# A change to a kernel

A Trainium2 kernel in raw Bass. Each change is traced through the code before it is run; then its result is given, and at the end why.

## The inputs

From the reference program:

~~~python
kernel_name = 'mk_xattn_ffn_d2_seqx_r4_d69b72'
~~~

The reference program's inputs, by name, type and shape:

~~~text
x: float32 [2, 512, 1024]
ctx_4096: float32 [2, 1024, 1024]
mask_SxS2_bk0: bool [512, 1024]
L0_xattn_w_q: float32 [1024, 1024]
L0_xattn_w_k: float32 [256, 1024]
L0_xattn_w_v: float32 [256, 1024]
L0_xattn_w_out: float32 [1024, 1024]
L0_ffn_W_base: float32 [1024, 1024]
L0_ffn_b_base: float32 [1024]
L0_ffn_enc0: float32 [32, 1024]
L0_ffn_enc1: float32 [8, 1024]
L0_ffn_coefs0: float32 [3, 1024, 32]
L0_ffn_coefs1: float32 [3, 1024, 8]
L0_ffn_mask0: bool [3, 1024, 32]
L0_ffn_mask1: bool [3, 1024, 8]
L1_xattn_x1_scale: float32 [1]
L1_xattn_x1_zp: float32 [1]
L1_xattn_x2_scale: float32 [1]
L1_xattn_x2_zp: float32 [1]
L1_ffn_W_res: float32 [16, 1024]
L1_ffn_W_pre: float32 [4, 1024]
L1_ffn_W_post: float32 [4, 1024]
L1_ffn_H_res_base: float32 [4, 4]
L1_ffn_H_pre_base: float32 [4]
L1_ffn_H_post_base: float32 [4]
L1_ffn_gate: float32 [1]
L1_ffn_W_branch: float32 [256, 256]
~~~

## The kernel

This version passes the check below. Parts that the changes do not touch are left out, as marked.

~~~python
from contextlib import ExitStack
import numpy as np
import concourse.bass as bass
import concourse.mybir as mybir
F32 = mybir.dt.float32
F32R = mybir.dt.float32r
BF16 = mybir.dt.bfloat16
U8 = mybir.dt.uint8
ALU = mybir.AluOpType
ACT = mybir.ActivationFunctionType
AX = mybir.AxisListType
ds = bass.ds
P = 128
B, S, D = 2, 512, 1024
S2 = 1024
TOK = B * S
# ... lines 17 to 20 left out
BG = B * GROUPS
KVT = GROUPS * DH // P
QT = S // P
NK = S2 // P
HALF = 512
MASKED = 3.3895313892515355e38
LN_EPS = 1e-5
QMIN, QMAX, QMID = 0.0, 255.0, 128.0
# ... lines 29 to 45 left out
class Handover:
    def __init__(self, nc, right, stack):
# ... lines 48 to 53 left out
        self.Vs = self.XTh[:, 6, 0:2 * NK * DH].bitcast(F32).rearrange("p (u k d) -> p u k d", u=2, k=NK)
# ... lines 55 to 60 left out
    def store_last(self, sp, KHd, KLd):
        rows, cols = slice((B * KVT - 1) * P, B * KVT * P), slice(HALF, S2)
        sp.dma_start(KHd[rows, cols], self.oh[:, 1, :].bitcast(F32)).then_inc(self.stored[1], 16)
        sp.dma_start(KLd[rows, cols], self.ol[:, 1, :].bitcast(F32)).then_inc(self.stored[1], 16)
# ... lines 65 to 74 left out
def stage_a(nc, ident, hand, x, ctx_in, ctxT, mask, w_q, w_k, w_v, quant, QHd, QLd, KHd, KLd, Vd, Q2d):
    with ExitStack() as stack:
        def sb(name, shape, dt=F32):
            return stack.enter_context(nc.sbuf_tensor(name, shape, dt))
        def sem(name):
            return stack.enter_context(nc.semaphore(name))
# ... lines 81 to 86 left out
        vst = [XS[:, r:r + 2, :].rearrange("p a n -> p (a n)").rearrange("p (g k d) -> p g k d", g=GROUPS, k=NK)
# ... lines 88 to 91 left out
        q2 = sb("a_q2", [P, 2, D], BF16)
# ... lines 93 to 100 left out
        psT = stack.enter_context(nc.psum_tensor("a_psT", [P, 2, KT, P], F32))
# ... lines 102 to 169 left out
        def _(sp):
# ... lines 171 to 174 left out
            def load_first_w(w, cols):
                src, r = weights(w)
                done = w_first[w] if cols is PART[0] else w_in[w]
                sp.dma_start(wst[:, w, cols], src[r * P:(r + 1) * P, cols]).then_inc(done, 16)
# ... lines 179 to 191 left out
            def store_q2(c):
                sp.wait_ge(q_step, c * 2 + 5)
                sp.dma_start(Q2d[c * P:(c + 1) * P, :], q2[:, c % 2, :]).then_inc(q2_stored[c % 2], 16)
            def store(m):
# ... lines 196 to 200 left out
                else:
                    b = int(m >= M_K1)
                    rows = slice(b * GROUPS * DH + r * P, b * GROUPS * DH + (r + 1) * P)
                    cols = slice(m % 2 * HALF, (m % 2 + 1) * HALF)
                    hi_dst, lo_dst = KHd[rows, cols], KLd[rows, cols]
# ... lines 206 to 268 left out
        def _(pe):
            def turn(src, s):
                for k in range(KT):
                    last = pe.transpose(psT[:, s % 2, k, :], src[:, k * P:(k + 1) * P], ident[:])
# ... lines 273 to 290 left out
            def product(m, mh, ml):
                w, cols = m // 2, slice(m % 2 * HALF, (m % 2 + 1) * HALF)
                pe.wait_ge(w_split, tile_parts(w))
                pe.wait_ge(mm_free, m + 1)
                for k in range(KT):
                    for a, b in ((WTh, mh), (WTh, ml), (WTl, mh)):
                        last = pe.matmul(psM[:, m % 4, :], a[:, w % 2, k, :], b[:, k, cols],
# ... lines 298 to 349 left out
        def _(act):
# ... lines 351 to 375 left out
            def tokens_hi(t):
                act.wait_ge(turned, t + 1)
                act.activation(XTh[:, :, t * P:(t + 1) * P], psT[:, t % 2, :, :], ACT.Copy).then_inc(x_hi, 1)
# ... lines 379 to 430 left out
        def _(dve):
# ... lines 432 to 449 left out
            def tokens_lo(t):
                dve.wait_ge(x_hi, t + 1)
                c = slice(t * P, (t + 1) * P)
                lo_part(XTl[:, :, c], XTh[:, :, c], psT[:, t % 2, :, :], x_split)
# ... lines 454 to 459 left out
            def norm_scales(t):
# ... lines 461 to 464 left out
                dve.scalar_tensor_tensor(out=nmr[:, c], in0=mv[:, t, 0:1], scalar=-1.0, in1=rstd[:, c],
                                         op0=ALU.mult, op1=ALU.mult).then_inc(scales_ready, 1)
            def store_lo(m):
                dve.wait_ge(mm_hi, store_index(m) + 1)
                dve.scalar_tensor_tensor(out=ol[:, m % 2, :], in0=psM[:, m % 4, :],
                                         scalar=inv_root if M_Q <= m < M_K1 else 1.0,
                                         in1=oh[:, m % 2, :].bitcast(F32), op0=ALU.mult,
# ... lines 472 to 479 left out
            def quantise(c):
# ... lines 481 to 486 left out
                dve.tensor_scalar(q2[:, u, :], qy[:, u, :], ROUND, -(ROUND + QMID), ALU.add, ALU.add
# ... lines 488 to 555 left out
        def _(pool):
            identity(pool, ident, setup)
            pool.memset(eps[:], LN_EPS).then_inc(setup, 1)
            for t in range(NT):
# ... lines 560 to 565 left out
                pool.tensor_scalar(xn[:, t % 2, :], XS[:, t, :], rstd[:, t:t + 1], nmr[:, t:t + 1],
                                   ALU.mult, ALU.add).then_inc(xn_ready, 1)
            pool.wait_ge(par_ready, 1)
            pool.wait_ge(v_stored, 16)
            for c in range(2 * NK):
                pool.wait_ge(q_in[c % 2], 16 * (c // 2 + 1))
                pool.wait_ge(q_step, c * 2 + 1)
                pool.tensor_scalar(qy[:, c % 2, :], cst[:, c % 2, :], qinv[:, 0:1], qs[:, 1:2], ALU.mult, ALU.add
                                   ).then_inc(q_scaled, 1)
class LastUnit:
    def __init__(self, stack, nc):
        def sem(name):
            return stack.enter_context(nc.semaphore(name))
# ... lines 579 to 585 left out
    def take(self, PT, Vs, rec, wide, sums, Os, AOs, psO, one):
        self.PT, self.Vs, self.rec, self.wide, self.sums, self.Os, self.AOs, self.psO, self.one = (
            PT, Vs, rec, wide, sums, Os, AOs, psO, one)
    def weigh(self, pe, kts):
        UQ = 2 * P
        pe.wait_ge(self.kept[kts[0] // (NK // 2)], BG * QT * HPG)
        for kt in kts:
            for h in range(HPG):
                last = pe.matmul(self.psO[h * DH:(h + 1) * DH, 1, UQ:2 * UQ], self.Vs[:, 1, kt, :],
                                 self.PT[:, 1, kt, h, :], start=(kt == 0), stop=(kt == NK - 1))
        if kts[-1] == NK - 1:
# ... lines 597 to 607 left out
    def reciprocals(self, dve):
        dve.reciprocal(self.rec[:, 1, :], self.sums[:, 1, :]).then_inc(self.rec_ready, 1)
    def spread_out(self, pool, u):
        n = QT * HPG
        pool.tensor_tensor(self.wide.rearrange("p t (h d) -> p (t h) d", d=DH),
                           self.rec[:, u, :].unsqueeze(2).to_broadcast([P, n, DH]),
                           self.one.unsqueeze(2).to_broadcast([P, n, DH]), ALU.mult).then_inc(self.rec_ready, 1)
# ... lines 615 to 617 left out
    def normalise(self, dve):
        dve.wait_ge(self.spread_done, BG)
        dve.wait_ge(self.stored[1], 16 * (BG // 2))
        dve.tensor_tensor(self.AOs[:, 1, :], self.psO[:, 1, :], self.Os[:], ALU.mult).then_inc(self.AO_ready, 1)
# ... lines 622 to 627 left out
def stage_b(nc, ident, hand, QHd, QLd, KHd, KLd, Vd, AOd, early, start_early_loads, end):
    with ExitStack() as stack:
        def sb(name, shape, dt=F32):
            return stack.enter_context(nc.sbuf_tensor(name, shape, dt))
        def sem(name):
            return stack.enter_context(nc.semaphore(name))
        STEPS = QT * HPG
        BODY = 2 * STEPS
        UNIT = 2 * HPG
        UQ = 2 * P
        assert UNIT == NK
        PR = 4
        PARTS = (slice(0, NK // 2), slice(NK // 2, NK))
        mins = sb("b_mins", [P, 4])
        sums = sb("b_sums", [P, 2, STEPS])
# ... lines 643 to 651 left out
        PT = sb("b_PT", [P, 2, NK, HPG, UQ])
        psS = stack.enter_context(nc.psum_tensor("b_psS", [P, 2, S2], F32))
        psT = stack.enter_context(nc.psum_tensor("b_psT", [P, NK, P], F32))
        psO = stack.enter_context(nc.psum_tensor("b_psO", [P, 2, S], F32))
        end.take(PT, Vs, rec, wide, sums, Os, AOs, psO, one)
# ... lines 657 to 671 left out
        def _(sp):
# ... lines 673 to 677 left out
            for u in range(2):
                sp.wait_ge(hand.stored[u], 32 * (KT + B * KVT))
                sp.wait_ge(hand.q2_stored[u], 16 * NK)
            sp.wait_ge(hand.v_stored, 16 * B)
# ... lines 682 to 694 left out
        def _(pe):
# ... lines 696 to 704 left out
            def weigh(it, k, first=False):
# ... lines 706 to 711 left out
                cols = slice(unit % 2 * UQ, (unit % 2 + 1) * UQ)
                for h in range(HPG):
                    last = pe.matmul(psO[h * DH:(h + 1) * DH, u, cols], Vs[:, u, kt, :], PT[:, unit % 2, kt, h, :],
                                     start=(kt == 0), stop=(kt == NK - 1))
                if kt == NK - 1:
# ... lines 717 to 723 left out
            def turn(it, k, first):
                pe.wait_ge(probs, it * BODY + (k + 1))
                for f in range(2):
                    if not (first and k == 0):
                        pe.wait_ge(kept[f], it * BODY + k)
                    for kt in range(NK)[PARTS[f]]:
                        last_t = pe.transpose(psT[:, kt, :], Pr[:, k % PR, kt * P:(kt + 1) * P], ident[:])
# ... lines 731 to 757 left out
        def _(act):
            def exponentials(it, k, first=False):
                if first and k == 1:
                    act.wait_ge(hand.v_stored, 16 * B)
# ... lines 762 to 769 left out
                act.activation(Pr[:, k % PR, :], Sc[:, k % 4, :], ACT.Exp, bias=mins[:, k % 4:k % 4 + 1], scale=-1.0,
                               accum_out=sums[:, u, j:j + 1]).then_inc(probs, 1)
            def keep(it, k, first=False):
# ... lines 773 to 776 left out
                act.copy(PT[:, (k // UNIT) % 2, PARTS[0], k % HPG, queries(k)], psT[:, PARTS[0], :]).then_inc(kept[0], 1)
# ... lines 778 to 799 left out
        def _(dve):
            def mask_min(it, k, first=False):
# ... lines 802 to 808 left out
                dve.tensor_tensor_reduce(out=Sc[:, k % 4, :], in0=psS[:, k % 2, :], in1=mbias[:, qt, :], scale=1.0,
                                         scalar=3.4e38, op0=ALU.add, op1=ALU.min,
                                         accum_out=mins[:, k % 4:k % 4 + 1]).then_inc(masked, 1)
            def keep(it, k, first=False):
# ... lines 813 to 816 left out
                dve.tensor_copy(PT[:, (k // UNIT) % 2, PARTS[1], k % HPG, queries(k)], psT[:, PARTS[1], :]
                                ).then_inc(kept[1], 1)
            def reciprocals(bg, u):
                dve.wait_ge(probs, (bg + 1) * STEPS)
                dve.reciprocal(rec[:, u, :], sums[:, u, :]).then_inc(rec_ready, 1)
            def normalise(bg, u, stores):
# ... lines 823 to 826 left out
                dve.tensor_tensor(AOs[:, u, :], psO[:, u, :], Os[:], ALU.mult).then_inc(AO_ready, 1)
# ... lines 828 to 842 left out
            dve.tensor_scalar(mbias[:, 0, HALF:], mk8[:, 0, HALF:], -MASKED, MASKED, ALU.mult, ALU.add
# ... lines 844 to 852 left out
        def _(pool):
            pool.wait_ge(hand.mask_in, 16)
            pool.tensor_scalar(mbias[:, 0, 0:HALF], mk8[:, 0, 0:HALF], -MASKED, MASKED, ALU.mult, ALU.add
                               ).then_inc(mbias_first, 1)
            for qt in range(1, QT):
                pool.tensor_scalar(mbias[:, qt, :], mk8[:, qt, :], -MASKED, MASKED, ALU.mult, ALU.add
                                   ).then_inc(gp_ready, 1)
            for u in range(2):
                pool.wait_ge(hand.stored[u], 32 * (KT + B * KVT))
# ... lines 862 to 890 left out
class QuantLoads:
    def __init__(self, nc, stack, right):
        self.WOh = right.enter_context(nc.sbuf_tensor("WOh", [P, KT, D], F32R, side="right"))
        self.q2 = self.WOh[:].bitcast(BF16).rearrange("p k (a n) -> p (k a) n", a=2)
        self.par = stack.enter_context(nc.sbuf_tensor("d_par", [P, 4], F32))
        self.par_in = stack.enter_context(nc.semaphore("d_par_in"))
        self.q2_in = [stack.enter_context(nc.semaphore(f"d_q2in{b}")) for b in range(B)]
    def start(self, sp, quant, Q2d):
        for i in range(4):
            sp.dma_start(self.par[:, i:i + 1], quant[i].partition_broadcast(P)).then_inc(self.par_in, 16)
        for b in range(B):
            rows = Q2d[b * S2:(b + 1) * S2, :].rearrange("(k p) n -> p k n", p=P)
            sp.dma_start(self.q2[:, b * NK:(b + 1) * NK, :], rows).then_inc(self.q2_in[b], 16)
class TailLoads:
    NL = STREAMS * STREAMS + 2 * STREAMS
    def __init__(self, nc, stack, at):
        def sb(name, shape, offset):
            return nc.alloc_sbuf_tensor_at(name, shape, F32, offset=at + offset)
        KB = 1024
        self.wn = sb("e_wn", [self.NL, D], 0)
        self.wb = sb("e_wb", [P, CH // P, CH], 4 * KB)
        self.base = sb("e_base", [P, self.NL], 6 * KB)
        self.gt = sb("e_gate", [P, 1], 6 * KB + 4 * self.NL)
        self.w_in = stack.enter_context(nc.semaphore("e_w_in"))
        self.par_in = stack.enter_context(nc.semaphore("e_par_in"))
    def start(self, sp, W_res, W_pre, W_post, H_res_base, H_pre_base, H_post_base, gate, W_branch):
        NR, NL, base = STREAMS * STREAMS, self.NL, self.base
        sp.dma_start(self.wn[0:NR, :], W_res).then_inc(self.w_in, 16)
        sp.dma_start(self.wn[NR:NR + STREAMS, :], W_pre).then_inc(self.w_in, 16)
        sp.dma_start(self.wn[NR + STREAMS:NL, :], W_post).then_inc(self.w_in, 16)
        sp.dma_start(self.wb[:], W_branch.rearrange("(k p) n -> p k n", p=P)).then_inc(self.par_in, 16)
        sp.dma_start(base[:, 0:NR], H_res_base.rearrange("i j -> (i j)").partition_broadcast(P)
                     ).then_inc(self.par_in, 16)
        sp.dma_start(base[:, NR:NR + STREAMS], H_pre_base.partition_broadcast(P)).then_inc(self.par_in, 16)
        sp.dma_start(base[:, NR + STREAMS:NL], H_post_base.partition_broadcast(P)).then_inc(self.par_in, 16)
        sp.dma_start(self.gt[:], gate.partition_broadcast(P)).then_inc(self.par_in, 16)
class Streams:
    def __init__(self, nc, stack):
        def sb(name, shape):
            return stack.enter_context(nc.sbuf_tensor(name, shape, F32))
        self.rstd, self.nmr, self.meansq = sb("rstd", [P, NT]), sb("nmr", [P, NT]), sb("meansq", [P, NT])
        self.rowterm = sb("rowterm", [P, NT])
        self.gate_exp = sb("gate_exp", [P, 1])
        self.LG = sb("logits", [P, NT, TailLoads.NL])
        self.XN = nc.alloc_sbuf_tensor_at("XN", [P, NT, D], F32, offset=nc.sbuf_base)
def stage_cd(nc, ident, XR, streams, right, early, late, tail_in, x, W_base, b_base, AOd, quant, Q2d, enc0, enc1, coefs0, coefs1, mask0,
            mask1, fourier, end, sems):
    with ExitStack() as stack:
        def sb(name, shape, dt=F32):
            return stack.enter_context(nc.sbuf_tensor(name, shape, dt))
        def sem(name):
            return stack.enter_context(nc.semaphore(name))
        def sb_right(name, shape):
            return stack.enter_context(nc.sbuf_tensor(name, shape, F32R, side="right"))
        rstd, nmr, meansq, rowterm, LG, XN = (streams.rstd, streams.nmr, streams.meansq, streams.rowterm, streams.LG,
                                              streams.XN)
        WOh, WOl = late.WOh, right.enter_context(nc.sbuf_tensor("WOl", [P, KT, D], F32R, side="right"))
        freed, KB = nc.sbuf_top, 1024
        colterm = nc.alloc_sbuf_tensor_at("d_colterm", [P, B, D], F32, offset=freed)
        y = nc.alloc_sbuf_tensor_at("d_y", [P, 2, D], F32, offset=freed + 8 * KB)
        q1 = nc.alloc_sbuf_tensor_at("d_q1", [P, 2, D], BF16, offset=freed + 16 * KB)
        q1T = nc.alloc_sbuf_tensor_at("d_q1T", [P, 2, KT, P], BF16, offset=freed + 20 * KB)
        tail = TailLoads(nc, sems, freed + 24 * KB)
        Lh, Ll = sb_right("c_Lh", [P, 2, KT, P]), sb_right("c_Ll", [P, 2, KT, P])
        WEh, WEl = sb("WEh", [P, KT, D], F32R), sb("WEl", [P, KT, D], F32R)
        top = nc.sbuf_base
        fr = nc.alloc_sbuf_tensor_at("c_fr", [P, KT, D], F32, offset=top - KT * D * 4)
# ... lines 958 to 964 stand in the diff
        st = sb("c_st", [P, 12])
        mv = sb("c_mv", [P, 2])
        sd = sb("c_sd", [P, 1])
        eps = sb("c_eps", [P, 1])
        NL = TailLoads.NL
        NR = STREAMS * STREAMS
        COLS = 4
        PAD = P // COLS
        LG_GROUPS = ((0, QT), (QT, NT - 2), (NT - 2, NT))
        xT = nc.alloc_sbuf_tensor_at("d_xT", [P, KT, S], F32, offset=top - 4 * D * 4)
        lt = nc.alloc_sbuf_tensor_at("d_lt", [P, TOK], F32, offset=top - 5 * D * 4)
        wT = sb("d_wT", [P, KT, PAD])
        q2, par, q2_in, par_in = late.q2, late.par, late.q2_in, late.par_in
        identb = sb("d_identb", [P, P], BF16)
        rowsum = sb("d_rowsum", [P, NT])
        inv1 = sb("d_inv1", [P, 1])
        s12 = sb("d_s12", [P, 1])
        dd = sb("d_dd", [P, 2])
        sd12 = sb("d_sd12", [P, 2])
        kdd = sb("d_kdd", [P, 1])
        qscale = sb("d_qscale", [P, NT])
        qbias = sb("d_qbias", [P, NT])
        moments = sb("d_moments", [P, NT, 2])
        sds = sb("d_sds", [P, NT])
# ... lines 989 to 994 stand in the diff
        c_shift = sb("d_c_shift", [P, NT])
        c_term = sb("d_c_term", [P, NT, NL])
        psM = stack.enter_context(nc.psum_tensor("c_psM", [P, 2, D], F32))
        psT = stack.enter_context(nc.psum_tensor("c_psT", [P, 1, KT, P], F32))
        psB32 = stack.enter_context(nc.psum_tensor("d_psB", [P, HALF], F32))
        psB = psB32[:].bitcast(BF16).rearrange("p (k n) -> p k n", k=KT)
        psL = stack.enter_context(nc.psum_tensor("d_psL", [P, HALF], F32))
        logits_ps = (psL[:], psL[:], psM[:, 1, 0:HALF])
        turned_ps = (psB32[:], psL[:], psM[:, 1, HALF:D])
        setup = sem("c_setup")
        low = sem("c_low")
        T_done = sem("c_Tdone")
        T_step = sem("c_Tstep")
        T_split = sem("c_Tsplit")
        stacks_in = sem("c_stacks")
        x_in = [sem("c_x_first"), sem("c_x_rest")]
        bias_in = sem("c_bias_in")
        low_in = sem("c_low_in")
        fr_in = sem("c_fr_in")
        wo_in, w_in, ao_in = early.wo_in, early.w_in, early.ao_in
        wo_hi = sem("c_wo_hi")
        wo_split = sem("c_wo_split")
        Et_ready = sem("c_Et")
        lowrank = sem("c_lowrank")
        w_added = sem("c_w_added")
        we_hi = sem("c_we_hi")
        we_split = sem("c_we_split")
        op_hi = sem("c_op_hi")
        op_split = sem("c_op_split")
        mm_done = sem("c_mm")
        added = sem("c_added")
        ln = sem("c_ln")
        std_ready = sem("c_std")
        norm_par = sem("c_normpar")
        waited = sem("c_waited")
        normed = sem("c_normed")
        xn_turned = sem("c_xnturned")
        biased = sem("c_biased")
        sum_operands = sem("d_sum_operands")
        quant_setup = sem("d_quant_setup")
        quant_par = sem("d_quant_par")
        summed = sem("d_summed")
        col_ready = sem("d_col")
        scaled = sem("d_scaled")
        clipped = sem("d_clipped")
        offset = sem("d_offset")
        q_turned = sem("d_turned")
        q_kept = sem("d_kept")
        corrected = sem("d_corrected")
        q_done = sem("d_mm")
        resid = sem("d_resid")
        q_stats = sem("d_stats")
        q_moments = sem("d_moments_ready")
        q_std = sem("d_std")
        q_inverse = sem("d_inverse")
# ... lines 1050 to 1078 left out
        def psX(t):
            return psM[:, 0, :].rearrange("p (k n) -> p k n", k=KT) if t == NT - 1 else psT[:, 0, :, :]
# ... lines 1081 to 1135 left out
        def _(pe):
            def turn(dst_slot, rows, done):
                for k in range(KT):
                    last = pe.transpose(psT[:, dst_slot, k, :], rows[:, k * P:(k + 1) * P], ident[:])
                last.then_inc(done, 1)
            def layer(n, u, w_hi, w_lo, count):
# ... lines 1142 to 1144 left out
                cols = slice(n * HALF, (n + 1) * HALF)
                for k in range(KT):
                    for i, (a, w) in enumerate(((Lh, w_hi), (Lh, w_lo), (Ll, w_hi))):
                        last = pe.matmul(psM[:, u, cols], a[:, u, k, :], w[:, k, cols],
# ... lines 1149 to 1151 left out
            def first_layer():
                for k in range(KT):
                    pe.wait_ge(wo_split, k + 2)
                    if k == FIRST:
                        pe.wait_ge(op_split, 1)
                    for i, (a, w) in enumerate(((Lh, WOh), (Lh, WOl), (Ll, WOh))):
                        for n in range(2):
                            cols = slice(n * HALF, (n + 1) * HALF)
                            last = pe.matmul(psM[:, 0, cols], a[:, 0, k, :], w[:, k, cols],
                                             start=(k == 0 and i == 0), stop=(k == KT - 1 and i == 2))
                    if k == SPREAD_AT:
                        end.spread(pe, ident)
                last.then_inc(mm_done, 1)
            def low_product():
                pe.wait_ge(fr_in, 16)
                pe.wait_ge(low, 5)
                for t in range(KT):
                    for n in range(2):
                        cols = slice(n * HALF, (n + 1) * HALF)
                        last = pe.matmul(psT[64 * n:64 * n + RANK, 0].rearrange("p k n -> p (k n)")[:, cols],
                                         ws[:, t, :], fr[:, t, cols], start=(t == 0), stop=(t == KT - 1))
                last.then_inc(T_done, 1)
            def update(t):
                pe.wait_ge(Et_ready, t + 1)
                pe.wait_ge(w_added, t)
                for n in range(2):
                    cols = slice(n * (KT // 2), (n + 1) * (KT // 2))
                    mm = pe.matmul(psT[:, 0, cols, :].rearrange("p k n -> p (k n)"), Et[:, t % 2, :],
                                   TS[:, n * HALF:(n + 1) * HALF], start=True, stop=True)
                mm.then_inc(lowrank, 1)
            end.weigh(pe, range(2, NK // 2))
            end.weigh(pe, range(NK // 2, NK))
            first_layer()
            for t in range(1, NT):
                layer(0, t % 2, WOh, WOl, t + 1)
                if t in MID:
                    update(MID[t])
                if t == LAST:
                    pe.wait_ge(normed, 1)
                    pe.wait_ge(w_added, NT)
                    turn(0, src[:, 0, :], xn_turned)
                layer(1, t % 2, WOh, WOl, t + 1)
                if t == T_TILE:
                    low_product()
                if t in END:
                    update(END[t])
            pe.wait_ge(we_split, NT)
            def ffn_body(j, last):
                for u in range(2):
                    t = j * 2 + u
                    if not (last and u == 1):
                        pe.wait_ge(normed, t + 2)
                        pe.wait_ge(op_split, t + (NT + 1))
                        turn(0, src[:, 1 - u, :], xn_turned)
                    for n in range(2):
# ... lines 1207 to 1218 stand in the diff
                pe.wait_ge(offset, t + 1)
                if t >= 1:
                    pe.wait_ge(q_kept, t)
                for k in range(KT):
                    last = pe.transpose(psB[:, k, :], q1[:, t % 2, k * P:(k + 1) * P], identb[:])
                last.then_inc(q_turned, 1)
            def product_q(t):
                pe.wait_ge(q_kept, t + 1)
                if t < 2:
                    pe.wait_ge(added, 2 * NT + t + 1)
                else:
                    pe.wait_ge(resid, t - 1)
                for n in range(2):
                    cols = slice(n * HALF, (n + 1) * HALF)
                    for k in range(KT):
                        mm = pe.matmul(psM[:, t % 2, cols], q1T[:, t % 2, k, :], q2[:, t // QT * NK + k, cols],
                                       start=(k == 0), stop=(k == KT - 1))
                mm.then_inc(q_done, 1)
            def turn_weights():
                pe.wait_ge(tail.w_in, 48)
                pe.wait_ge(col_ready, B)
                for k in range(KT):
                    last = pe.transpose(psT[:, 0, k, 0:NL], tail.wn[:, k * P:(k + 1) * P], ident[0:NL, 0:NL])
                last.then_inc(w_turned, 1)
            def sum_weights():
                pe.wait_ge(w_kept, 4)
                pe.matmul(psL[:, 0:NL], ones32[:], wred[:], start=True, stop=True).then_inc(col_sums, 1)
            def turn_x(t):
                pe.wait_ge(resid, t + 1)
                if t == 0:
                    pe.wait_ge(w_kept, 4)
                elif t < NT - 1:
                    pe.wait_ge(x_kept, t)
                for k in range(KT):
                    last = pe.transpose(psX(t)[:, k, :], XR[:, t, k * P:(k + 1) * P], ident[:])
                last.then_inc(x_turned, 1)
            def logits(g):
                a, z = LG_GROUPS[g]
                pe.wait_ge(x_kept, z)
                if g == 0:
                    pe.wait_ge(col_sums, 2)
                elif g == 1:
                    pe.wait_ge(logits_kept, 1)
                elif g == 2:
                    pe.wait_ge(x_kept_low, 1)
                    pe.wait_ge(resid, NT)
                first = a % QT * P
                for i in range(KT // COLS):
                    for q in range(COLS):
                        k = q * (KT // COLS) + i
                        last = pe.matmul(logits_ps[g][q * PAD:(q + 1) * PAD, 0:(z - a) * P], wT[:, k, :],
                                         xT[:, k, first:first + (z - a) * P], start=(i == 0), stop=(i == KT // COLS - 1))
                last.then_inc(logits_mm, 1)
            def turn_logits(g):
                a, z = LG_GROUPS[g]
# ... lines 1274 to 1311 left out
        def _(act):
# ... lines 1313 to 1323 left out
            def norm_hi(u, count, mm_count):
                act.wait_ge(xn_turned, count)
                act.wait_ge(mm_done, mm_count)
                act.activation(Lh[:, u, :, :], psT[:, 0, :, :], ACT.Copy).then_inc(op_hi, 1)
# ... lines 1328 to 1347 left out
            for i in range(1, NT):
# ... lines 1349 to 1354 left out
                else:
                    act.wait_ge(T_done, 1)
                    for n in range(2):
                        cols = slice(n * HALF, (n + 1) * HALF)
                        act.activation(T32[:, cols], psT[64 * n:64 * n + RANK, 0].rearrange("p k n -> p (k n)")[:, cols],
# ... lines 1360 to 1379 left out
            def scale_y(t):
                act.wait_ge(quant_par, t + 1)
                if t >= 2:
                    act.wait_ge(offset, t - 1)
                act.activation(y[:, t % 2, :], XR[:, t, :], ACT.Relu, bias=qbias[:, t:t + 1], scale=qscale[:, t:t + 1]
                               ).then_inc(scaled, 1)
            def take_off(t):
# ... lines 1387 to 1389 left out
                act.activation(q1[:, t % 2, :], y[:, t % 2, :], ACT.Copy, bias=-(ROUND + QMID),
                               accum_out=rowsum[:, t:t + 1]).then_inc(offset, 1)
# ... lines 1392 to 1444 left out
        def _(dve):
# ... lines 1446 to 1450 left out
            def coefficients():
                dve.wait_ge(low_in, 16 * LOW_DMAS)
                dve.tensor_tensor(c0, c0, m0, ALU.mult)
                dve.tensor_tensor(c1, c1, m1, ALU.mult).then_inc(low, 1)
                dve.wait_ge(low, 1)
                for i, (c, r0, r1) in enumerate(((c0, 0, R0), (c1, R0, RANK))):
                    cv = c.rearrange("p e (t r) -> p e t r", t=KT)
                    dve.tensor_tensor(ws[:, :, r0:r1], cv[:, 0], cv[:, 1], ALU.add).then_inc(low, 1)
                    dve.wait_ge(low, 2 + 2 * i)
                    dve.tensor_tensor(ws[:, :, r0:r1], ws[:, :, r0:r1], cv[:, 2], ALU.add).then_inc(low, 1)
# ... lines 1461 to 1465 left out
            def norm_lo(u, count):
                lo_part(Ll[:, u, :, :], psT[:, 0, :, :], Lh[:, u, :, :], op_hi, count, op_split)
            def residual(t, u, tiles_before):
# ... lines 1469 to 1472 left out
                dve.tensor_tensor(row, row, psM[:, u, :], ALU.add).then_inc(added, 1)
# ... lines 1474 to 1483 left out
                dve.scalar_tensor_tensor(out=nmr[:, ds(t, 1)], in0=mv[:, 0:1], scalar=-1.0, in1=rstd[:, ds(t, 1)],
                                         op0=ALU.mult, op1=ALU.mult).then_inc(norm_par, 1)
                if tiles_before:
                    dve.tensor_tensor(qscale[:, ds(t, 1)], rstd[:, ds(t, 1)], inv1[:], ALU.mult)
                    dve.wait_ge(norm_par, t + (NT + 1))
                    dve.scalar_tensor_tensor(out=qbias[:, ds(t, 1)], in0=nmr[:, ds(t, 1)], scalar=inv1[:, 0:1],
                                             in1=par[:, 1:2], op0=ALU.mult, op1=ALU.add).then_inc(quant_par, 1)
            def encoder_columns(t):
                dve.tensor_copy(Et[:, t % 2, :], ES[:, t * P:(t + 1) * P].bitcast(F32)).then_inc(Et_ready, 1)
            def add_update(t):
# ... lines 1494 to 1496 left out
                dve.tensor_tensor(rows, psT[:, 0, :, :], rows, ALU.add).then_inc(w_added, 1)
# ... lines 1498 to 1500 left out
                lo_part(row_tile(WEl, t), wst[:, t % 2, :], row_tile(WEh, t), we_hi, t + 1, we_split)
            end.reciprocals(dve)
            lo_part(Ll[:, 0, 0:FIRST, :].rearrange("p k n -> p (k n)"), src[:, 0, 0:FIRST * P],
                    Lh[:, 0, 0:FIRST, :].rearrange("p k n -> p (k n)"), wo_hi, 1, wo_split)
            for k in range(KT):
                lo_part(WOl[:, k, :], XR[:, k, :], WOh[:, k, :], wo_hi, k + 2, wo_split)
                if k == FIRST - 1:
                    lo_part(Ll[:, 0, FIRST:, :].rearrange("p k n -> p (k n)"), src[:, 0, FIRST * P:],
                            Lh[:, 0, FIRST:, :].rearrange("p k n -> p (k n)"), op_hi, 1, op_split)
                if k == NORMALISE_AT:
                    end.normalise(dve)
            attention_lo(1)
            end.wait_stores(dve)
            coefficients()
            dve.wait_ge(x_in[0], 16)
            for i in range(1, NT):
                if i - 1 in END:
                    add_update(END[i - 1])
                if i == 2:
                    dve.wait_ge(x_in[1], 16)
                residual(i - 1, (i - 1) % 2, 0)
                if i == T_TILE + 1:
                    lo_part(lo_rows[0:RANK, 0, :], T32, hi_rows[0:RANK, 0, :], T_step, 3, T_split)
                if i + 1 < NT:
                    attention_lo(i + 1)
                if i - 1 in END:
                    weights_lo(END[i - 1])
                if i == T_TILE + 1:
                    dve.wait_ge(stacks_in, 16 * 6)
                    encoder_columns(0)
                    encoder_columns(1)
                if i in MID:
                    add_update(MID[i])
                    weights_lo(MID[i])
            def quant_parameters():
                dve.tensor_copy(identb[:], ident[:]).then_inc(quant_setup, 1)
                dve.wait_ge(par_in, 64)
                dve.reciprocal(inv1[:], par[:, 0:1]).then_inc(quant_setup, 1)
                dve.tensor_tensor(s12[:], par[:, 0:1], par[:, 2:3], ALU.mult).then_inc(quant_setup, 1)
                dve.tensor_scalar(dd[:], par[:, 1:4:2], -1.0, QMID, ALU.mult, ALU.add).then_inc(quant_setup, 1)
                dve.wait_ge(quant_setup, 4)
                dve.tensor_scalar(sd12[:], dd[:], s12[:, 0:1], None, ALU.mult).then_inc(quant_setup, 1)
                dve.wait_ge(quant_setup, 5)
                dve.tensor_scalar(kdd[:], sd12[:, 0:1], dd[:, 1:2], float(D), ALU.mult, ALU.mult).then_inc(quant_setup, 1)
                dve.wait_ge(quant_setup, 6)
            norm_lo(0, NT + 1)
            residual(LAST, LAST % 2, 0)
            quant_parameters()
            def ffn_body(j, last):
                for u in range(2):
                    t = j * 2 + u
                    if not (last and u == 1):
                        norm_lo(1 - u, t + (NT + 2))
                    if j > 0:
                        sum_parts(j - 1, u)
                    residual(t, u, NT)
# ... lines 1557 to 1564 stand in the diff
            def column_term(b):
                dve.wait_ge(summed, b + 1)
                dve.tensor_scalar(colterm[:, b, :], psT[:, 0, :, :].rearrange("p k n -> p (k n)"), sd12[:, 0:1],
                                  kdd[:, 0:1], ALU.mult, ALU.add).then_inc(col_ready, 1)
            def combine(t):
                row = XR[:, t, :]
                dve.wait_ge(corrected, t + 1)
                dve.wait_ge(q_done, t + 1)
                dve.scalar_tensor_tensor(out=row, in0=psM[:, t % 2, :], scalar=s12[:, 0:1], in1=row, op0=ALU.mult,
                                         op1=ALU.add).then_inc(resid, 1)
                dve.wait_ge(resid, t + 1)
                dve.bn_stats(st[:, 0:6], row[:, 0:HALF])
                dve.bn_stats(st[:, 6:12], row[:, HALF:D]).then_inc(q_stats, 1)
                dve.wait_ge(q_stats, t + 1)
                dve.bn_aggr(moments[:, t, :], st[:]).then_inc(q_moments, 1)
            def token_factors():
                dve.wait_ge(q_std, 1)
                dve.reciprocal(c_scale[:], rms[:]).then_inc(q_inverse, 1)
                dve.wait_ge(q_inverse, 1)
                dve.scalar_tensor_tensor(out=c_shift[:], in0=moments[:, :, 0], scalar=-1.0, in1=c_scale[:],
                                         op0=ALU.mult, op1=ALU.mult).then_inc(q_inverse, 1)
                dve.wait_ge(q_inverse, 2)
                dve.tensor_tensor(c_term[:], c_shift[:].unsqueeze(2).to_broadcast([P, NT, NL]),
                                  wsum[:].unsqueeze(1).to_broadcast([P, NT, NL]), ALU.mult).then_inc(q_inverse, 1)
                dve.wait_ge(q_inverse, 3)
                dve.wait_ge(quant_par, NT + 1)
                dve.tensor_tensor(c_term[:], c_term[:], tail.base[:].unsqueeze(1).to_broadcast([P, NT, NL]), ALU.add
                                  ).then_inc(q_inverse, 1)
            def norm_factors():
                dve.wait_ge(q_std, 2)
                dve.reciprocal(rstd[:], sds[:]).then_inc(q_inverse, 1)
                dve.wait_ge(q_inverse, 5)
                dve.scalar_tensor_tensor(out=nmr[:], in0=moments[:, :, 0], scalar=-1.0, in1=rstd[:],
                                         op0=ALU.mult, op1=ALU.mult)
            def place_logits(g, steps):
                a, z = LG_GROUPS[g]
                dve.wait_ge(logits_ready, steps)
                for t in range(a, z):
                    dve.scalar_tensor_tensor(out=LG[:, t, :], in0=LG[:, t, :], scalar=c_scale[:, t:t + 1],
                                             in1=c_term[:, t, :], op0=ALU.mult, op1=ALU.add)
            def sum_logits(g):
                a, z = LG_GROUPS[g]
                dve.wait_ge(logits_turned, g + 1)
                parts = turned_ps[g][:, 0:(z - a) * P].rearrange("p (q c n) -> p q n c", c=COLS, n=PAD)[:, :, 0:NL, :]
                dve.tensor_reduce(LG[:, a:z, :], parts, AX.X, ALU.add).then_inc(logits_ready, 1)
            for j in range(NT // 2 - 1):
                ffn_body(j, False)
            norm_lo(1, 2 * NT)
            for t in range(3):
                clip(t)
            residual(LAST - 1, 0, NT)
            column_term(0)
            column_term(1)
            residual(LAST, 1, NT)
            dve.memset(wT[:, :, NL:PAD], 0.0).then_inc(w_kept, 1)
            dve.wait_ge(w_turned, 1)
            dve.tensor_scalar(wT[:, :, 0:NR], psT[:, 0, :, 0:NR], 1.0 / SINK_TAU, None, ALU.mult).then_inc(w_kept, 1)
            dve.tensor_copy(wT[:, :, NR:NL], psT[:, 0, :, NR:NL]).then_inc(w_kept, 1)
            dve.wait_ge(w_kept, 3)
            dve.tensor_reduce(wred[:], wT[:, :, 0:NL].rearrange("p k n -> p n k"), AX.X, ALU.add).then_inc(w_kept, 1)
            clip(3)
            for t in range(NT):
                combine(t)
                if t + 4 < NT:
                    clip(t + 4)
                if t == 3:
                    dve.wait_ge(col_sums, 1)
                    dve.tensor_copy(wsum[:], psL[:, 0:NL]).then_inc(col_sums, 1)
            dve.wait_ge(x_turned, NT)
            dve.tensor_copy(xT[:, KT // 2:KT, slot(NT - 1)], psX(NT - 1)[:, KT // 2:KT, :]).then_inc(x_kept_low, 1)
            sum_logits(0)
            token_factors()
            dve.tensor_scalar(rowterm[:], rowsum[:], sd12[:, 1:2], None, ALU.mult)
            dve.wait_ge(q_inverse, 4)
            place_logits(0, 1)
            sum_logits(1)
            place_logits(1, 2)
            norm_factors()
            sum_logits(2)
            place_logits(2, 3)
        @block.gpsimd
        def _(pool):
            end.widen(pool)
            pool.wait_ge(end.weighed, BG * 2)
# ... lines 1649 to 1654 stand in the diff
                pool.wait_ge(normed, t + 1)
                pool.tensor_tensor(row, row, wst[:, 0, :], ALU.add).then_inc(biased, 1)
            for t in range(NT):
                pool.wait_ge(scaled, t + 1)
                pool.wait_ge(col_ready, t // QT + 1)
                if t >= NT - 2:
                    pool.wait_ge(added, 2 * NT + (t - NT + 3))
                if t >= 3:
                    pool.wait_ge(q_done, t - 1)
                pool.tensor_tensor(XR[:, t, :], XR[:, t, :], colterm[:, t // QT, :], ALU.add).then_inc(corrected, 1)
                if t == 2:
                    pool.wait_ge(tail.par_in, 80)
                    pool.tensor_scalar(tail.base[:, 0:NR], tail.base[:, 0:NR], 1.0 / SINK_TAU, None, ALU.mult
                                       ).then_inc(quant_par, 1)
        return tail
def stage_e(nc, ident, XR, streams, tail, out):
    with ExitStack() as stack:
        def sb(name, shape, dt=F32):
            return stack.enter_context(nc.sbuf_tensor(name, shape, dt))
        def sem(name):
            return stack.enter_context(nc.semaphore(name))
        NL = tail.NL
        NR = STREAMS * STREAMS
        PER_LOOP, LOOPS = 7, (1, 3, 3)
        assert 1 + PER_LOOP * sum(LOOPS) == SINK_ITERS
        CHAINS = 2
        CHT = CH // P
        wb, base, gt, par_in = tail.wb, tail.base, tail.gt, tail.par_in
        LG, XN, rowterm, rstd, nmr = streams.LG, streams.XN, streams.rowterm, streams.rstd, streams.nmr
        sb("e_below", [P, NT, D])
        MIX = 2 * STREAMS
        gi = sb("e_gi", [P, STREAMS, STREAMS])
        lift = sb("e_lift", [P, 2])
        soft2 = sb("e_soft2", [P, NT, 2, 2])
        mx = sb("e_mx", [P, NT, 2])
        hp = sb("e_hp", [P, NT, 2 * STREAMS])
        sums = sb("e_sums", [P, 2 * NT + 1])
        hinv = sb("e_hinv", [P, 2 * NT + 1])
        hs = sums[:, 0:2 * NT].rearrange("p (t g n) -> p t g n", g=2, n=1)
        gp = hinv[:, 2 * NT:2 * NT + 1]
        Z = sb("e_Z", [P, NT, STREAMS, STREAMS])
        zx = sb("e_zx", [P, NT, STREAMS])
        zc = sb("e_zc", [P, NT, STREAMS])
        E0 = sb("e_E0", [P, NT, STREAMS, STREAMS])
        M = sb("e_M", [P, NT, STREAMS, STREAMS])
        MT = sb("e_MT", [P, NT, STREAMS, STREAMS])
        T = sb("e_T", [P, NT, STREAMS, STREAMS])
        ra = sb("e_ra", [P, NT, STREAMS])
        cb = sb("e_cb", [P, NT, STREAMS])
        H = sb("e_H", [P, NT, NR])
        xpT = sb("e_xpT", [P, 2, CHT, P])
        yp = sb("e_yp", [P, 2, D])
        dp = sb("e_dp", [P, 2, STREAMS, P])
        dg = sb("e_dg", [P, 2, STREAMS, 2, P])
        psT = stack.enter_context(nc.psum_tensor("e_psT", [P, 2, KT, P], F32))
# ... lines 1710 to 1713 left out
        psZ = [psT[:, t // 2, t % 2 * 4:t % 2 * 4 + 4, :].rearrange("p k n -> p (k n)") for t in range(4)] + \
# ... lines 1715 to 1737 left out
        def psD(u):
            return psT[:, u, :, :].rearrange("p k n -> p (k n)")
# ... lines 1740 to 1863 left out
        def _(dve):
# ... lines 1865 to 1869 left out
            dve.tensor_reduce(zx[:], Zl, AX.X, ALU.max).then_inc(lg, 1)
# ... lines 1871 to 1874 left out
            dve.tensor_reduce(zc[:], Z[:].rearrange(by_col), AX.X, ALU.max).then_inc(lg, 1)
# ... lines 1876 to 1879 left out
            dve.tensor_reduce(zx[:], E0[:], AX.X, ALU.add).then_inc(lg, 1)
            dve.wait_ge(lg, 5)
            dve.reciprocal(ra[:], zx[:]).then_inc(lg, 1)
            dve.tensor_reduce(mx[:], LG[:, :, NR:NL].rearrange("p t (g n) -> p t g n", g=2), AX.X, ALU.max
# ... lines 1884 to 1888 left out
            def times(n, axis, factor, out, src):
                for c, g in groups:
                    f = factor[:, g, :].unsqueeze(axis).to_broadcast([P, g.stop - g.start, STREAMS, STREAMS])
                    dve.wait_ge(chain, n + c)
                    dve.tensor_tensor(out[:, g], src[:, g], f, ALU.mult).then_inc(chain, 1)
            def inverse_sum(n, out):
                for c, g in groups:
                    dve.wait_ge(chain, n + c)
                    dve.tensor_reduce(zx[:, g, :], T[:, g], AX.X, ALU.add).then_inc(chain, 1)
# ... lines 1898 to 1920 left out
            dve.reciprocal(hinv[:], sums[:]).then_inc(lg, 1)
            iterations(LOOPS[1], n)
            times(n, 3, ra, M, M)
            for c, g in groups:
                dve.wait_ge(chain, n + CHAINS + c)
                dve.tensor_scalar(cb[:, g, :], cb[:, g, :], float(np.exp(LIFT)), None, ALU.mult).then_inc(chain, 1)
# ... lines 1927 to 1941 left out
            dve.scalar_tensor_tensor(out=Hv, in0=Tf, scalar=gp,
                                     in1=gi[:].rearrange("p i j -> p (i j)").unsqueeze(1).to_broadcast([P, NT, NR]),
                                     op0=ALU.mult, op1=ALU.add).then_inc(sink, 1)
            dve.wait_ge(sink, LOOPS[2] + 1)
            def mix(t):
                dve.wait_ge(post_added, t + 1)
                rows = STREAMS - pe_rows(t)
                for n in range(STREAMS):
                    for i in range(rows):
# ... lines 1951 to 1954 left out
                        dve.scalar_tensor_tensor(out=r, in0=XN[:, t, n * CH:(n + 1) * CH], scalar=H[:, t, ij:ij + 1],
                                                 in1=r, op0=ALU.mult, op1=ALU.add).then_inc(mixed, 1)
# ... lines 1957 to 1959 left out
        def _(pool):
# ... lines 1961 to 1968 left out
            pool.tensor_scalar(sums[:, 2 * NT:2 * NT + 1], streams.gate_exp[:], 1.0, None, ALU.add
# ... lines 1970 to 1972 left out
            pool.tensor_tensor(soft2[:], hv[:, :, :, 0:2], hv[:, :, :, 2:4], ALU.add).then_inc(soft_step, 1)
            pool.wait_ge(soft_step, 2)
            pool.tensor_tensor(hs, soft2[:, :, :, 0:1], soft2[:, :, :, 1:2], ALU.add).then_inc(soft_step, 1)
            pool.wait_ge(lg, 8)
            pool.tensor_tensor(hv, hv, over_streams(hinv[:, 0:2 * NT].rearrange("p (t g) -> p t g", g=2)), ALU.mult).then_inc(soft_step, 1)
# ... lines 1978 to 1981 left out
            pool.tensor_scalar(gt[:], gp, -1.0, 1.0, ALU.mult, ALU.add).then_inc(gate_step, 1)
            pool.wait_ge(gate_step, 2)
            pool.wait_ge(setup, 4)
            pool.tensor_scalar(gi[:], gi[:], gt[:, 0:1], None, ALU.mult).then_inc(gate_step, 1)
# ... lines 1986 to 1997 left out
def feature_tiles(ctx):
    return ctx.reshape(B, S2, KT, P).transpose(0, 2, 3, 1).reshape(-1, S2)
def program(nc, x, ctx_in, ctxT, mask, w_q, w_k, w_v, w_out, W_base, b_base, enc0, enc1, coefs0, coefs1, mask0, mask1,
# ... lines 2001 to 2005 left out
    Vd = scratch("Vd", [BG, P, NK * DH], F32)
    Q2d = scratch("Q2d", [B * S2, D], BF16)
# ... lines 2008 to 2024 left out
def kernel(**inputs):
# ... lines 2026 to 2051 left out
    return result.results[0]["out_0"].reshape(B, S, D)
~~~

## The check

Each version is built for the chip and then run in the instruction-level simulator with its race detector on. The run must end, and the outputs must be finite and agree with the reference within bounds. A version can fail by a data race, a semaphore race, a deadlock, NaN or inf, wrong values, a read of memory that it has not written, or a refusal by the build. The simulator fills memory that was never written with NaN and refuses most reads of bytes that still belong to an earlier tile. The race detector takes semaphore waits and drains, with what follows from them, as order. Queue order serves between TensorE's matmuls and transposes, except in the row-tile case below; on another engine it does not order a compute instruction's write after an earlier compute instruction's read, whatever the distance. It also counts as data races, when nothing orders them, two engines on one PSUM bank and 32-partition quadrant, reads included; two matmuls from different row tiles of one tiling mode into one bank and quadrant; and two Pool instructions in which different Q7 cores both read or both write the same 16 partitions, the cores being counted from each operand's start partition. A wait on an engine's compute instruction covers its earlier compute instructions. Most reads of SBUF or PSUM bytes last written under another tensor's name are refused, padding included.

## Change 1, to the kernel above

~~~diff
--- before.py
+++ after.py
@@ -958,7 +958,7 @@
         lowr = nc.alloc_sbuf_tensor_at("c_lowr", [P, 4, D], F32, offset=top - (KT + 4) * D * 4)
         src = early.src
         wst = early.wst
-        qsum = nc.alloc_sbuf_tensor_at("d_qsum", [P, B, D], F32, offset=nc.sbuf_base)
+        qsum = nc.alloc_sbuf_tensor_at("d_qsum", [P, B, D], F32R, offset=nc.sbuf_base)
         TS = sb("c_TS", [3 * RANK, D], F32R)
         ES = sb("c_ES", [3 * RANK, D], F32R)
         Et = sb("c_Et", [3 * RANK, 2, P], F32R)
@@ -989,6 +989,7 @@
         rms = sb("d_rms", [P, NT])
         rms_eps = sb("d_rms_eps", [P, 1])
         ones32 = sb("d_ones32", [P, P])
+        ones_r = sb("d_ones_r", [P, P], F32R)
         wred = sb("d_wred", [P, NL])
         wsum = sb("d_wsum", [P, NL])
         c_scale = sb("d_c_scale", [P, NT])
@@ -1207,12 +1208,12 @@
                         layer(n, u, WEh, WEl, t + (NT + 1))
             def column_sums(b):
                 pe.wait_ge(q2_in[b], 16)
-                pe.wait_ge(sum_operands, 2 * (b + 1) + 1)
+                pe.wait_ge(sum_operands, 2 * (b + 1) + 2)
                 pe.wait_ge(op_split, 2 * NT)
                 pe.wait_ge(col_ready, b)
                 for n in range(2):
                     cols = slice(n * HALF, (n + 1) * HALF)
-                    last = pe.matmul(psT[:, 0, :, :].rearrange("p k n -> p (k n)")[:, cols], ones32[:],
+                    last = pe.matmul(psT[:, 0, :, :].rearrange("p k n -> p (k n)")[:, cols], ones_r[:],
                                      qsum[:, b, cols], start=True, stop=True)
                 last.then_inc(summed, 1)
             def turn_q(t):
@@ -1557,8 +1558,9 @@
             def sum_parts(b, n):
                 dve.wait_ge(q2_in[b], 16)
                 cols = slice(n * HALF, (n + 1) * HALF)
-                dve.tensor_reduce(qsum[:, b, cols], q2[:, b * NK:(b + 1) * NK, cols].rearrange("p k n -> p n k"), AX.X,
-                                  ALU.add).then_inc(sum_operands, 1)
+                with nc.allow_low_precision(reason="sums of NK integers of at most QMID are exact in this format"):
+                    dve.tensor_reduce(qsum[:, b, cols], q2[:, b * NK:(b + 1) * NK, cols].rearrange("p k n -> p n k"),
+                                      AX.X, ALU.add).then_inc(sum_operands, 1)
             def clip(t):
                 dve.wait_ge(scaled, t + 1)
                 dve.tensor_scalar(y[:, t % 2, :], y[:, t % 2, :], QMAX, ROUND, ALU.min, ALU.add).then_inc(clipped, 1)
@@ -1649,6 +1651,7 @@
             pool.memset(eps[:], LN_EPS).then_inc(setup, 1)
             pool.memset(rms_eps[:], RMS_EPS * LN_EPS)
             pool.memset(ones32[:], 1.0).then_inc(sum_operands, 1)
+            pool.tensor_scalar(ones_r[:], ones32[:], 1.0, None, ALU.mult).then_inc(sum_operands, 1)
             pool.wait_ge(bias_in, 16)
             with pool.Fori(0, NT) as t:
                 row = XR[:, ds(t, 1), :].rearrange("p a n -> p (a n)")
~~~

### Trace

1. The diff, hunk by hunk.
 - Hunk 1: `d_qsum` becomes F32R. Shape [P, B, D] and offset `nc.sbuf_base` stay.
 - Hunk 2: new SBUF tensor `d_ones_r` [P, P] F32R, 512 bytes per partition, after `d_ones32`.
 - Hunk 3: `column_sums` waits for `sum_operands` at `2 * (b + 1) + 2` instead of `+ 1`. Its stationary operand is `ones_r` instead of `ones32`. The output is still in `psT`.
 - Hunk 4: `sum_parts` is wrapped in `nc.allow_low_precision`. Its `tensor_reduce` has the same operands and increment.
 - Hunk 5: Pool gains `tensor_scalar(ones_r, ones32, 1.0, None, mult)`, which increments `sum_operands`.

2. Hunk 1, layout and legality. `qsum` takes B * D * 4 = 2 * 1024 * 4 = 8192 bytes from the base at its line. `TS` and `ES` follow at the same base, 4096 bytes each, so `qsum` covers exactly those two. F32R has the same 4-byte size, so the footprint is unchanged. Are all bytes that PE reads written under the name `d_qsum`? `sum_parts(b, n)` writes `qsum[:, b, cols]` for n = 0 and 1, 512 columns each, so each b has 1024 columns written. That covers everything read.

3. Hunk 1, numbers. `q2` holds `QMIN..QMAX` values less `QMID`, so magnitudes are at most 128. A sum over NK = 8 of them is at most 1024 in magnitude, an integer that needs few mantissa bits. Rounding to the reduced format loses nothing, and the ones are exact too. PSUM accumulates in fp32: 128 rows times 1024 is 131072, far below 2^24. Values stay right.

4. Hunk 2, space. Growth is 512 bytes per partition, and the full total cannot be formed because allocations are left out. Does the new tensor shift an overlay? `qsum`, `fr`, `lowr`, `xT` and `lt` are placed from `nc.sbuf_base` or `top`, values taken before `ones_r` is allocated, so none of them moves. `ones_r` lies above `TS`, `ES` and the other `sb` tensors, outside the 8192 bytes of `qsum`. No overlap is seen.

5. Hunk 3, the counts. Pool now contributes 2 increments to `sum_operands`, and DVE contributes 2 per b. With NT = 1024 / 128 = 8, `ffn_body` runs for j = 0, 1, 2. `sum_parts(j - 1, u)` runs at j = 1 (b = 0, two increments) and at j = 2 (b = 1, two increments). `column_sums(0)` waits for 4 = 2 + 2, and `column_sums(1)` for 6 = 2 + 4. Both are reachable, so no hang comes from here.

6. Can 4 be met by other increments, such as three of DVE and one of Pool? Pool issues both of its increments before its `Fori` loop, whose trips increment `biased`. DVE's first `sum_parts` comes after `residual(0, 0, NT)` and `residual(1, 1, NT)` of j = 0. PE's `turn` for those tiles waits for `normed`. Whether `residual` waits for `biased` is in lines left out (1469 to 1472), as it was for the earlier wait at 3. The same structure carries the two Pool increments as carried one: if a wait on a later Pool instruction precedes `sum_parts`, it covers both. Nothing printed shows the mixture becoming newly possible.

7. Hunk 3, the matmul. Both operands are F32R, as the `Lh` and `WOh` products are. Output columns per matmul are 512, one bank of fp32. `start=True, stop=True` is used on each of the two halves, which lie in different banks. The waits on `op_split` at 16 and on `col_ready` at b are unchanged, so the bank order against readers is as before. `ones_r` is read over [P, P], and Pool writes all of it under its own name. `sum_weights` still reads `ones32`, whose writer remains the Pool memset. PE reaches that matmul after `column_sums` has waited on Pool's later increment.

8. Hunk 4. The context manager covers a reduction whose output is now F32R, which is the case that a low-precision check concerns. No instruction, wait or increment is added or dropped by it. The operand slice and `AX.X` are the same.

9. Hunk 5, the neighbours on Pool:
 `pool.memset(ones32[:], 1.0).then_inc(sum_operands, 1)`
 `pool.tensor_scalar(ones_r[:], ones32[:], 1.0, None, ALU.mult).then_inc(sum_operands, 1)`
 `pool.wait_ge(bias_in, 16)`
 Operands are in SBUF and the op is one Pool already uses elsewhere, so it is legal. Writing F32R through a computing instruction gives PE a rounded operand.

10. What orders the read of `ones32` after the memset that writes it? The memset increments `sum_operands` to 1, but no `pool.wait_ge(sum_operands, 1)` stands between the two lines. The next wait on Pool, for `bias_in`, comes after the read. No drain is printed between them either. They are adjacent, so no intervening instruction carries an order.

11. Could Pool's queue order itself serve? The Trainium skill's GPSIMD page states that consecutive Pool instructions are not a barrier between cores: completion gates whatever waits on the semaphore and does not hold back the next instruction. Here both operands cover partitions 0 to 127 from the same start, so core k reads only what core k wrote, and stale data on silicon is less likely than in the cross-core case. The check, however, takes only waits and drains as order, and grants queue order explicitly to TensorE alone.

12. The printed code agrees with that demand even for same-partition Pool chains. `soft2` is written with `soft_step`, then `pool.wait_ge(soft_step, 2)` precedes its read. `gt` is written with `gate_step`, and `pool.wait_ge(gate_step, 2)` precedes the `gi` product that reads it. DVE does likewise: `coefficients` waits for `low` and `quant_parameters` waits for `quant_setup` before reading what was just written. The new pair lacks such a line.

13. Does PE's wait repair it? `column_sums` waiting for 4 orders PE after both Pool instructions, but says nothing of the order between the memset's write and the `tensor_scalar` read. The suspicion stays open: a read after write on 512 bytes per partition of `d_ones32`, unordered.

14. Weighing. Counts, shapes, numbers, names and overlays hold. The one fault is the unguarded Pool read of `ones32` directly after its memset. It stands on every schedule, because no wait exists between the two lines, and it comes before any output. The forecast is a data race between the two Pool instructions; the remaining doubt is whether the detector lets same-core Pool order stand.

Verdict before the run: it fails with a data race (chance of passing: 12 in 100).

### Result

The version failed with a data race.

~~~text
RaceCondition: Single-core race (core 0)
READ(d_ones32) without proper synchronization with prior op WRITE(d_ones32) which is Pool instruction #58, but this READ is only synchronized with Pool instructions through #54.
Prior Instruction I-7359 :  PL Memset out=[dt.float32@d_ones32_set:[[128, 128], [1, 128]]] mode=Const constant=1065353216  update:S[d_sum_operands]++1
Current Instruction I-7360 :  PL TensorScalarPtr out=[dt.float32r@d_ones_r_set:[[128, 128], [1, 128]]] in=[dt.float32@d_ones32_set:[[128, 128], [1, 128]], 1] op0=AluOpType.mult reverse0=False op1=AluOpType.bypass reverse1=False apply_transpose=False is_tensor_scalar_addr=False is_scalar_tensor_tensor=False is_tensor_tensor_scan=False negate_second_output=False  update:S[d_sum_operands]++1
~~~

## Trying a fix

Step 10 found this fault. Prior I-7359 is Pool's Memset, instruction #58; current I-7360 reads d_ones32, while its own synchronization reaches only #54. The repair tried here supplies a Pool wait for the memset's sum_operands increment between the two lines.

~~~diff
--- before.py
+++ after.py
@@ -1652,4 +1652,5 @@
             pool.memset(rms_eps[:], RMS_EPS * LN_EPS)
             pool.memset(ones32[:], 1.0).then_inc(sum_operands, 1)
+            pool.wait_ge(sum_operands, 1)
             pool.tensor_scalar(ones_r[:], ones32[:], 1.0, None, ALU.mult).then_inc(sum_operands, 1)
             pool.wait_ge(bias_in, 16)
~~~

The wait orders the read after the memset and changes no count; PE still reaches 4 and 6. DVE's increments on sum_operands are safe if ordered after this wait, likely through biased and a left-out wait in residual. Otherwise a semaphore race could appear. The 512 bytes of ones_r might also meet an earlier tensor still in use, a fault the first could hide. Both seem unlikely, so a pass is expected. Chance of passing: 87 in 100.

The patched version passed the check.

The pass confirms that the wait closes the race and that neither the wait at 1 nor those at 4 and 6 raises a semaphore race; the patched version was not run on a chip. The patch cures the fault. A wait on the memset covers the Pool instructions before it, so the wait also orders what follows on Pool after those earlier instructions. The forecast's path through `biased` rests on left-out lines of `residual`, and the run does not show which wait orders DVE's increments.

## Why change 1 failed

The deciding rule comes from the check's text: waits and drains count as order, and queue order serves between TensorE instructions only. Before the change no Pool instruction printed here read `ones32`; its reader was PE, behind waits on `sum_operands`.

Whether a chip would be harmed is not settled. Each Q7 core reads only partitions it wrote itself, while the stale reads that the Trainium skill's GPSIMD page reports are of partitions that a different core wrote.

The trace in hindsight. Steps 9 to 12 hold and decided it: the adjacent pair, the missing wait, and the contrast with the waits on `soft_step` and `gate_step`. The result settles the doubt left in step 14: the detector does not let same-core Pool order stand. Step 6 raised a second suspicion, that other increments could meet the wait at 4, and rested on left-out lines of `residual`. The patched version keeps the counts of 4 and 6 and adds a wait at 1; its pass shows that the check raises no semaphore race at any of them. An increment that a wait did not count is safe when it is ordered after the wait, or after the increments that the wait counted. The pass also agrees with the numbers in step 3 and with the layout in step 2 and the finding of no overlap in step 4, which the patch leaves alone. Step 4 goes too far in one point: `ones_r` lies above only those `sb` tensors allocated before it, while `wred`, `wsum`, `c_scale`, `c_shift` and `c_term` are allocated after it.

To carry over. When an added Pool instruction reads a tile that a preceding Pool instruction writes, look for something that orders the read after the write: a wait on the writer or on a later Pool compute instruction, a drain, or a wait on another engine that has itself waited for the writer. An increment that another engine waits for does not order the pair unless Pool then waits for that engine before the read.
